# A change to a kernel

A Trainium2 kernel in Tile for eight cores. Each change is traced through the code before it is run; then its result is given, and at the end why.

## The kernel

This version passes the check below. Parts that the changes do not touch are left out, as marked.

~~~python
import concourse.bass as bass
from concourse import mybir
from concourse.kernels.custom_comms.mesh import (
    tile_mesh_allgather_device,
    tile_mesh_alltoall_device,
)
BF = mybir.dt.bfloat16
F16 = mybir.dt.float16
F32 = mybir.dt.float32
AF = mybir.ActivationFunctionType
ALU = mybir.AluOpType
AX = mybir.AxisListType
GROUPS = [list(range(8))]
NB = 4
NC = 4
NT = NB * NC
def input_shard_spec():
    return {}
def kernel(tc, ins, outs):
    nc = tc.nc
    x_d = ins["L0_attn_hidden_states"][:, :, :].flatten_outer_dims()
    win = ins["L0_attn_in_proj_w"]
    cw = ins["L0_attn_conv_weight"]
    cb = ins["L0_attn_conv_bias"]
    dtb = ins["L0_attn_dt_bias"]
    alog = ins["L0_attn_A_log"]
    dD = ins["L0_attn_D"]
    nw_d = ins["L0_attn_norm_weight"]
    wo_d = ins["L0_attn_out_proj_w"]
    wres, wpre, wpost = ins["L0_ffn_W_res"], ins["L0_ffn_W_pre"], ins["L0_ffn_W_post"]
    hres, hpre, hpost = ins["L0_ffn_H_res_base"], ins["L0_ffn_H_pre_base"], ins["L0_ffn_H_post_base"]
    gate_d, wb_d = ins["L0_ffn_gate"], ins["L0_ffn_W_branch"]
    out = outs[0][:, :, :].flatten_outer_dims()
    pid = nc.partition_id()
    ch = pid // 2
    dh = pid % 2
    ds = bass.ds
    from contextlib import ExitStack
    es = ExitStack()
    with es, nc.allow_low_precision(reason="bf16 matmul operands"), nc.allow_non_contiguous_dma(reason="small parameter loads"):
        cp = es.enter_context(tc.sbuf_pool(name="const", bufs=1))
# ... lines 42 to 45 left out
        xr = ep.tile([128, NT, 1024], BF, name="xr")
        xTs = [cp.tile([128, 8, 512], BF, name=f"xT{b}") for b in range(NB)]
        wzT = cp.tile([128, 8, 512], BF, name="wzT")
        wxT = cp.tile([128, 8, 768], BF, name="wxT")
        w32T = cp.tile([128, 8, 32], BF, name="w32T")
        r2 = cp.tile([128, 4], F32, name="r2")
        mhalf = cp.tile([128, 4], F32, name="mhalf")
        nc.vector.memset(mhalf[:], -0.5)
        def bcast(ap_1d, n):
            return ap_1d.unsqueeze(0).to_broadcast([128, n])
        def load_w(dst, row0, n):
            for j in range(n):
                nc.sync.dma_start_transpose(out=dst[:, :, j * 128:(j + 1) * 128], in_=win[ds(row0 + j * 128, 128), :])
        rsa = cp.tile([128, NT], F32, name="rsa")
        mva = cp.tile([128, NT, 2], F32, name="mva")
        ves = {}
        def ln_stats(tt):
            src = xr[:, tt, :]
            st = wk.tile([128, 2, 6], F32, name="st", bufs=4)
            for i in range(2):
                nc.vector.bn_stats(out=st[:, i, :], in_=src[:, i * 512:(i + 1) * 512])
            mv, rs = mva[:, tt, :], rsa[:, tt:tt + 1]
            nc.vector.bn_aggr(out=mv, in_=st[:].rearrange("p a b -> p (a b)"))
            ve = wk.tile([128, 1], F32, name="ve", bufs=4)
            nc.vector.tensor_scalar(ve[:], mv[:, 1:2], 1e-5, None, ALU.add)
            nc.gpsimd.tensor_tensor(rs, ve[:], mhalf[:, 0:1], ALU.pow)
        def ln_apply(tt):
            src, mv, rs = xr[:, tt, :], mva[:, tt, :], rsa[:, tt:tt + 1]
            nb = wk.tile([128, 1], F32, name="nb", bufs=4)
            nc.vector.scalar_tensor_tensor(nb[:], mv[:, 0:1], -1.0, rs, ALU.mult, ALU.mult)
            nc.scalar.activation(src, src, AF.Identity, bias=nb[:], scale=rs)
        def ln_trans(tt):
            tp = ps.tile([128, 8, 128], BF, name="sp", bufs=2)
            for k in range(8):
                nc.tensor.transpose(tp[:, k, :], xr[:, tt, k * 128:(k + 1) * 128], ident[:])
            for eng, k0 in ((nc.vector.tensor_copy, 0), (nc.scalar.copy, 4)):
                eng(xTs[0][:, k0:k0 + 4, tt * 128:(tt + 1) * 128], tp[:, k0:k0 + 4, :])
        def ln_tile(tt):
            ln_stats(tt)
            ln_apply(tt)
            nc.sync.dma_start_transpose(out=xTs[tt // 4][:, :, tt % 4 * 128:(tt % 4 + 1) * 128], in_=xr[:, tt, :])
        hxs, szs = {}, {}
        def silu2(dst, p, scale):
            th = wk.tile([128, 512], F32, name="th", bufs=2)
            nc.scalar.activation(th[:], p, AF.Tanh, scale=scale)
            nc.vector.scalar_tensor_tensor(dst, th[:], 1.0, p, ALU.add, ALU.mult)
        def proj_z(b):
            sz = wk.tile([128, 4, 512], BF, name="sz", bufs=3)
            szs[b] = sz
            for c in range(4):
                p = ps.tile([128, 512], F32, name="mm", bufs=2)
                for k in range(8):
                    nc.tensor.matmul(p[:], lhsT=xTs[b][:, k, c * 128:c * 128 + 128], rhs=wzT[:, k, :], start=(k == 0), stop=(k == 7))
                silu2(sz[:, c, :], p[:], 0.5)
                yield
        def proj_x(b):
            hx = wk.tile([128, 6, 515], BF, name="hx", bufs=3)
            hxs[b] = hx
            nc.gpsimd.memset(hx[:, :, 0:3], 0.0)
            for a in (4, 5, 0, 1, 2, 3):
                p = ps.tile([128, 512], F32, name="mm", bufs=2)
                for k in range(8):
                    nc.tensor.matmul(p[:], lhsT=wxT[:, k, a * 128:(a + 1) * 128], rhs=xTs[b][:, k, :], start=(k == 0), stop=(k == 7))
                nc.scalar.copy(hx[:, a, 3:515], p[:])
                yield
        w32 = ep.tile([32, 1024], BF, name="w32")
        identf = cp.tile([128, 128], F32, name="identf")
        ident = cp.tile([128, 128], BF, name="ident")
        base_b = cp.tile([128, 24], BF, name="base_b")
        order = es.enter_context(ExitStack())
        order.enter_context(tc.manual_schedule(engines={mybir.EngineType.PE, mybir.EngineType.SP}))
        with tc.manual_schedule():
            for tt in range(4):
                nc.scalar.dma_start(out=xr[:, tt, :], in_=x_d[tt * 128:(tt + 1) * 128, :])
            load_w(wzT[:], pid * 512, 4)
            nc.gpsimd.memset(identf[:], 0.0)
            nc.gpsimd.affine_select(out=identf[:], in_=identf[:], compare_op=ALU.not_equal, fill=1.0, base=0, pattern=[[-1, 128]], channel_multiplier=1)
            nc.vector.tensor_copy(ident[:], identf[:])
            nc.gpsimd.dma_start(out=w32[24:32, :], in_=win[ds(10240 + pid * 8, 8), :])
            nc.gpsimd.dma_start(out=w32[0:8, :], in_=wres[ds(dh * 8, 8), :])
            nc.gpsimd.dma_start(out=w32[8:16, :], in_=wres[ds(8 - dh * 8, 8), :])
            nc.gpsimd.dma_start(out=w32[16:20, :], in_=wpre[:, :])
            nc.gpsimd.dma_start(out=w32[20:22, :], in_=wpost[ds(dh * 2, 2), :])
            nc.gpsimd.dma_start(out=w32[22:24, :], in_=wpost[ds(2 - dh * 2, 2), :])
            cwt = cp.tile([128, 6, 4], BF, name="cwt")
            nc.scalar.dma_start(out=cwt[:, 4, :], in_=cw[ds(4096 + pid * 128, 128), :])
            nc.scalar.dma_start(out=cwt[:, 5, :], in_=cw[ds(5120 + pid * 128, 128), :])
            cb_bc = cp.tile([128, 2], BF, name="cb_bc")
            nc.scalar.dma_start(out=cb_bc[:, 0:1], in_=cb[ds(4096 + pid * 128, 128)].unsqueeze(1))
            nc.scalar.dma_start(out=cb_bc[:, 1:2], in_=cb[ds(5120 + pid * 128, 128)].unsqueeze(1))
            nc.scalar.dma_start(out=cwt[:, 0:4, :], in_=cw[ds(pid * 512, 512), :].rearrange("(a p) k -> p a k", p=128))
            cb_row = cp.tile([1, 512], BF, name="cb_row")
            nc.scalar.dma_start(out=cb_row[:], in_=cb[ds(pid * 512, 512)].unsqueeze(0))
            dtb_b = cp.tile([128, 8], BF, name="dtb_b")
            nc.scalar.dma_start(out=dtb_b[:], in_=bcast(dtb[ds(pid * 8, 8)], 8))
            alog_b = cp.tile([128, 8], BF, name="alog_b")
            nc.scalar.dma_start(out=alog_b[:], in_=bcast(alog[ds(pid * 8, 8)], 8))
            dD_b = cp.tile([128, 8], BF, name="dD_b")
            nc.scalar.dma_start(out=dD_b[:], in_=bcast(dD[ds(pid * 8, 8)], 8))
            gate_b = cp.tile([128, 1], BF, name="gate_b")
            nc.scalar.dma_start(out=gate_b[:], in_=bcast(gate_d[:], 1))
            nw_c = cp.tile([128, 4], BF, name="nw_c")
            nc.scalar.dma_start(out=nw_c[:], in_=nw_d[ds(pid * 512, 512)].rearrange("(a p) -> p a", p=128))
            wb = cp.tile([128, 2, 256], BF, name="wb")
            nc.scalar.dma_start(out=wb[:], in_=wb_d[:, :].rearrange("(a p) c -> p a c", p=128))
            zg = proj_z(0)
            ln_stats(0)
            ln_stats(1)
            ln_apply(0)
            ln_trans(0)
            ln_stats(2)
            ln_apply(1)
            next(zg)
            ln_trans(1)
            ln_stats(3)
            ln_apply(2)
            next(zg)
            ln_trans(2)
            ln_apply(3)
            next(zg)
            ln_trans(3)
            for tt in range(4, 8):
                nc.sync.dma_start(out=xr[:, tt, :], in_=x_d[tt * 128:(tt + 1) * 128, :])
            load_w(wxT[:, :, 512:640], 8192 + pid * 128, 1)
            load_w(wxT[:, :, 640:768], 9216 + pid * 128, 1)
            load_w(wxT[:, :, 0:256], 4096 + pid * 512, 2)
            for tt in range(8, 12):
                nc.sync.dma_start(out=xr[:, tt, :], in_=x_d[tt * 128:(tt + 1) * 128, :])
            load_w(wxT[:, :, 256:512], 4096 + pid * 512 + 256, 2)
            for tt in range(12, NT):
                nc.sync.dma_start(out=xr[:, tt, :], in_=x_d[tt * 128:(tt + 1) * 128, :])
            nc.sync.dma_start_transpose(out=w32T[:], in_=w32[:])
            nc.gpsimd.dma_start(out=base_b[:, 0:8], in_=bcast(hres[ds(dh * 2, 2), :].flatten(), 8))
            nc.gpsimd.dma_start(out=base_b[:, 8:16], in_=bcast(hres[ds(2 - dh * 2, 2), :].flatten(), 8))
            nc.gpsimd.dma_start(out=base_b[:, 16:20], in_=bcast(hpre[:], 4))
            nc.gpsimd.dma_start(out=base_b[:, 20:22], in_=bcast(hpost[ds(dh * 2, 2)], 2))
            nc.gpsimd.dma_start(out=base_b[:, 22:24], in_=bcast(hpost[ds(2 - dh * 2, 2)], 2))
            next(zg)
        xnos = {}
        onesf = cp.tile([128, 128], F32, name="onesf")
        nc.vector.memset(onesf[:], 1.0)
        upperf = cp.tile([128, 128], F32, name="upperf")
        nc.gpsimd.affine_select(out=upperf[:], in_=onesf[:], compare_op=ALU.is_ge, fill=0.0, base=0, pattern=[[1, 128]], channel_multiplier=-1)
        ones1 = cp.tile([1, 128], BF, name="ones1")
        nc.vector.memset(ones1[:], 1.0)
        cwh = cp.tile([128, 24], BF, name="cwh")
        nc.vector.tensor_scalar(cwh[:], cwt[:].rearrange("p a k -> p (a k)"), 0.5, None, ALU.mult)
        cdiag = cp.tile([128, 6, 4, 128], BF, name="cdiag")
        identb = lambda n: ident[:].unsqueeze(1).to_broadcast([128, n, 128])
        for lo, hi, eng in ((16, 24, nc.vector), (0, 4, nc.gpsimd), (4, 8, nc.gpsimd), (8, 12, nc.gpsimd), (12, 16, nc.gpsimd)):
            eng.tensor_tensor(cdiag[:].rearrange("p a k c -> p (a k) c")[:, lo:hi, :], identb(hi - lo), cwh[:, lo:hi].unsqueeze(2).to_broadcast([128, hi - lo, 128]), ALU.mult)
        cbh = cp.tile([1, 512], BF, name="cbh")
        nc.vector.tensor_scalar(cbh[:], cb_row[:], 0.5, None, ALU.mult)
        cbf = cp.tile([128, 2], F32, name="cbf")
        nc.vector.tensor_scalar(cbf[:], cb_bc[:], 0.5, None, ALU.mult)
        ddiag = cp.tile([128, 8, 128], BF, name="ddiag")
        nc.gpsimd.tensor_tensor(ddiag[:], identb(8), dD_b[:].unsqueeze(2).to_broadcast([128, 8, 128]), ALU.mult)
        nwf = cp.tile([128, 4], F32, name="nwf")
        nc.vector.tensor_scalar(nwf[:], nw_c[:], 0.5, None, ALU.mult)
        dmask = cp.tile([128, 8], F32, name="dmask")
        nc.vector.tensor_reduce(dmask[:], identf[:].rearrange("p (q h) -> p h q", h=8), AX.X, ALU.add)
        cmask = cp.tile([128, 2], F32, name="cmask")
        nc.vector.tensor_reduce(cmask[:], identf[:].rearrange("p (g c h) -> p c g h", g=8, c=2), AX.XY, ALU.add)
        gsel = cp.tile([128, 8], F32, name="gsel")
        nc.vector.tensor_reduce(gsel[:], identf[:].rearrange("p (g e) -> p g e", g=8), AX.X, ALU.add)
        glo = cp.tile([128, 2], F32, name="glo")
        nc.vector.tensor_tensor(glo[:, 0:1], gsel[:, 0:1], gsel[:, 1:2], ALU.add)
        nc.vector.scalar_tensor_tensor(glo[:, 1:2], gsel[:, 2:3], -1.0, gsel[:, 3:4], ALU.mult, ALU.subtract)
        dm16 = cp.tile([64, 8, 128], F16, name="dm16")
        nc.vector.tensor_copy(dm16[:], dmask[0:64, :].unsqueeze(2).to_broadcast([64, 8, 128]))
        lE = cp.tile([128, NT, 128], F16, name="lE")
        nc.gpsimd.memset(lE[:, 0, :], 0.0)
        nc.gpsimd.affine_select(out=lE[:, 0, :], in_=lE[:, 0, :], compare_op=ALU.not_equal, fill=1.0, base=-64, pattern=[[-1, 64], [0, 2]], channel_multiplier=1)
        nc.vector.tensor_copy(lE[64:128, 1:NT, :], lE[64:128, 0, :].unsqueeze(1).to_broadcast([64, NT - 1, 128]))
        rEs = []
        em = cp.tile([128, 128], F16, name="em")
        nc.gpsimd.memset(em[:], 0.0)
        nc.gpsimd.affine_select(out=em[:], in_=em[:], compare_op=ALU.is_ge, fill=-60000.0, base=64, pattern=[[1, 64], [0, 2]], channel_multiplier=-1)
        for i in range(2):
            rE = cp.tile([128, 8, 128], F16, name=f"rE{i}")
            nc.vector.tensor_copy(rE[64:128], em[64:128, :].unsqueeze(1).to_broadcast([64, 8, 128]))
            rEs.append(rE)
        ecum = cp.tile([128, NT, 8], F32, name="ecum")
        dec = cp.tile([128, NT, 8], F32, name="dec")
        wvb = cp.tile([128, NT, 8], BF, name="wvb")
        V = cp.tile([64, 8, 128], F16, name="V")
        lgts = []
        def decays():
            dtp = ps.tile([128, NT, 32], F32, name="aux", bufs=1)
            for tt in range(NT):
                for k in range(8):
                    nc.tensor.matmul(dtp[:, tt, :], lhsT=xTs[tt // 4][:, k, tt % 4 * 128:(tt % 4 + 1) * 128], rhs=w32T[:, k, :], start=(k == 0), stop=(k == 7))
            yield
            lgt = cp.tile([128, NT, 24], F32, name="lgt")
            nc.vector.tensor_copy(lgt[:], dtp[:, :, 0:24])
            lgts.append(lgt)
            dtx = ep.tile([128, NT, 8], F32, name="dtx")
            nc.vector.tensor_tensor(dtx[:], dtp[:, :, 24:32], dtb_b[:].unsqueeze(1).to_broadcast([128, NT, 8]), ALU.add)
            dtv = ep.tile([128, NT, 8], F32, name="dtv")
            nc.scalar.activation(dtv[:], dtx[:], AF.Softplus)
            lnd = ep.tile([128, NT, 8], F32, name="lnd")
            nc.vector.tensor_scalar(lnd[:], dtv[:], 1e-19, None, ALU.max)
            nc.scalar.activation(lnd[:], lnd[:], AF.Ln)
            nc.vector.tensor_tensor(lnd[:], lnd[:], dtx[:], ALU.min)
            negA = cp.tile([128, 8], F32, name="negA")
            nc.scalar.activation(negA[:], alog_b[:], AF.Exp)
            av = ep.tile([128, NT, 8], F32, name="av")
            nc.vector.scalar_tensor_tensor(av[:], dtv[:], -1.0, negA[:].unsqueeze(1).to_broadcast([128, NT, 8]), ALU.mult, ALU.mult)
            nc.vector.tensor_scalar(av[:], av[:], -70.0, None, ALU.max)
            avf = av[:].rearrange("p t h -> p (t h)")
            lndf = lnd[:].rearrange("p t h -> p (t h)")
            a4 = wk.tile([128, 8, 4, 16], F32, name="y", bufs=2)
            nc.vector.tensor_copy(a4[:], av[:].rearrange("p (q c) h -> p q (c h)", c=2).unsqueeze(2).to_broadcast([128, 8, 4, 16]))
            l4 = wk.tile([128, 8, 4, 16], F32, name="S", bufs=2)
            nc.gpsimd.memset(l4[:], 0.0)
            nc.vector.tensor_scalar(l4[:, :, 2:4, :], lnd[:].rearrange("p (q c) h -> p q (c h)", c=2).unsqueeze(2).to_broadcast([128, 8, 2, 16]), -1.0, None, ALU.mult)
            for half in range(2):
                yield
                c4 = ps.tile([64, 4, 128], F32, name=("aux", "yd")[half], bufs=1)
                for j in range(4):
                    q = half * 4 + j
                    nc.tensor.matmul(c4[:, j, :], lhsT=a4[:, q, :, :].rearrange("p g e -> p (g e)"), rhs=upperf[:], start=True, stop=False)
                    nc.tensor.matmul(c4[:, j, :], lhsT=l4[:, q, :, :].rearrange("p g e -> p (g e)"), rhs=identf[:], start=False, stop=True)
                hi = wk.tile([64, 4, 128], F16, name="xs", bufs=2)
                nc.vector.tensor_copy(hi[:], c4[:])
                lo = wk.tile([64, 4, 128], F16, name="xw", bufs=2)
                nc.vector.tensor_tensor(lo[:], c4[:], hi[:], ALU.subtract)
                tv = wk.tile([64, 4, 128], F16, name="yn", bufs=2)
                nc.vector.tensor_scalar(tv[:], lo[:], gsel[0:64, 1:2], glo[0:64, 1:2], ALU.mult, ALU.add)
                nc.vector.scalar_tensor_tensor(V[:, half * 4:half * 4 + 4, :], hi[:], gsel[0:64, 0:1], tv[:], ALU.mult, ALU.add)
                nc.vector.tensor_scalar(tv[:], lo[:], gsel[0:64, 3:4], glo[0:64, 0:1], ALU.mult, ALU.add)
                nc.vector.scalar_tensor_tensor(tv[:], hi[:], gsel[0:64, 2:3], tv[:], ALU.mult, ALU.add)
                for c2 in range(2):
                    nc.vector.tensor_scalar(lE[0:64, half * 8:half * 8 + 8, :].rearrange("p (q c) s -> p q c s", c=2)[:, :, c2, :], tv[:], cmask[0:64, c2:c2 + 1], None, ALU.mult)
            yield
            cum = ps.tile([128, 128], F32, name="yo", bufs=1)
            nc.tensor.matmul(cum[:], lhsT=upperf[:], rhs=avf, start=True, stop=True)
            cums = ep.tile([128, 128], F32, name="cums")
            nc.vector.tensor_copy(cums[:], cum[:])
            nc.scalar.activation(ecum[:].rearrange("p t h -> p (t h)"), cums[:], AF.Exp)
            yield
            tot = ps.tile([128, 128], F32, name="xc", bufs=1)
            nc.tensor.matmul(tot[:], lhsT=onesf[:], rhs=avf, start=True, stop=True)
            nc.scalar.activation(dec[:].rearrange("p t h -> p (t h)"), tot[:], AF.Exp)
            wv = ep.tile([128, NT, 8], F32, name="wv")
            wvf = wv[:].rearrange("p t h -> p (t h)")
            nc.vector.tensor_tensor(wvf, tot[:], cums[:], ALU.subtract)
            nc.vector.tensor_tensor(wvf, wvf, lndf, ALU.add)
            nc.scalar.activation(wvb[:].rearrange("p t h -> p (t h)"), wvf, AF.Exp)
        bcs, gms, btoks, sends, recvs = {}, {}, {}, {}, {}
        def bc_conv(b):
            hx = hxs[b]
            bcT = []
            for a in (4, 5):
                p = ps.tile([128, 512], F32, name="mm", bufs=2)
                for k in range(4):
                    nc.tensor.matmul(p[:], lhsT=cdiag[:, a, k, :], rhs=hx[:, a, k:k + 512], start=(k == 0), stop=(k == 3))
                th = wk.tile([128, 512], F32, name="th", bufs=2)
                nc.scalar.activation(th[:], p[:], AF.Tanh, bias=cbf[:, a - 4:a - 3])
                nc.gpsimd.tensor_scalar(th[:], th[:], 1.0, None, ALU.add)
                t = wk.tile([128, 512], BF, name=f"bc{a}")
# ... lines 307 to 309 left out
        def bc_scores(b):
            BT, CT = bcs[b]
            gp = ps.tile([128, 4, 128], F32, name="yo", bufs=1)
            for c in range(4):
                nc.tensor.matmul(gp[:, c, :], lhsT=BT[:, c * 128:(c + 1) * 128], rhs=CT[:, c * 128:(c + 1) * 128], start=True, stop=True)
            gm = wk.tile([128, 4, 128], BF, name="gm")
            nc.vector.tensor_tensor(gm[:], gp[:], upperf[:].unsqueeze(1).to_broadcast([128, 4, 128]), ALU.mult)
            gms[b] = gm
        def bc_tok(b):
            BT, CT = bcs[b]
            bt = ps.tile([128, 4, 128], BF, name="aux", bufs=1)
            for c in range(3):
                nc.tensor.transpose(bt[:, c, :], BT[:, c * 128:(c + 1) * 128], ident[:])
            btok = wk.tile([128, 3, 128], BF, name="btok")
            nc.scalar.copy(btok[:], bt[:, 0:3, :])
            btoks[b] = btok
        xss, Es, yns, Ss, Sbs, xws = {}, {}, {}, {}, {}, {}
        def p1(t):
# ... lines 328 to 333 left out
            E = wk.tile([128, 8, 128], BF, name="E", bufs=2)
            for hf in range(2):
                sp = ps.tile([128, 512], F32, name="sp", bufs=2)
# ... lines 337 to 339 left out
            xc = ps.tile([128, 512], F32, name="xc", bufs=1)
# ... lines 341 to 344 left out
            xs = wk.tile([128, 512], BF, name="xs", bufs=2)
            silu2(xs[:], xc[:], 1.0)
            xss[t] = xs
            if c < 3:
                xw = wk.tile([128, 512], BF, name="xw", bufs=2)
                nc.gpsimd.tensor_tensor(xw[:].rearrange("p (h q) -> p h q", h=8), xs[:].rearrange("p (h q) -> p h q", h=8), wvb[:, t, :].unsqueeze(2).to_broadcast([128, 8, 64]), ALU.mult)
                xws[t] = xw
        def pm(t):
            E = Es[t]
            nc.vector.tensor_tensor(E[:], E[:], gms[t // 4][:, t % 4, :].unsqueeze(1).to_broadcast([128, 8, 128]), ALU.mult)
        def p2(t):
            b, c = t // 4, t % 4
            BT, CT = bcs[b]
            E, xs = Es[t], xss[t]
            y = wk.tile([128, 512], F32, name="y", bufs=2)
            if c > 0:
                yo = ps.tile([128, 512], F32, name="yo", bufs=1)
                nc.tensor.matmul(yo[:], lhsT=CT[:, c * 128:(c + 1) * 128], rhs=Sbs[t - 1][:], start=True, stop=True)
                nc.vector.tensor_tensor(y[:].rearrange("p (h q) -> p h q", h=8), yo[:].rearrange("p (h q) -> p h q", h=8), ecum[:, t, :].unsqueeze(2).to_broadcast([128, 8, 64]), ALU.mult)
            yd = ps.tile([128, 512], F32, name="yd", bufs=1)
# ... lines 365 to 371 left out
            sq = wk.tile([128, 512], BF, name="sq", bufs=1)
            ss = wk.tile([128, 1], F32, name="ss", bufs=4)
            nc.scalar.activation(sq[:], y[:], AF.Square, accum_out=ss[:])
            rs = wk.tile([128, 1], F32, name="rsg", bufs=4)
            nc.gpsimd.tensor_scalar(rs[:], ss[:], 1.0 / 512, 1e-5, ALU.mult, ALU.add)
            nc.gpsimd.tensor_tensor(rs[:], rs[:], mhalf[:, 0:1], ALU.pow)
            yn = wk.tile([128, 512], BF, name="yn", bufs=2)
            nc.vector.scalar_tensor_tensor(yn[:], y[:], rs[:], szs[b][:, c, :], ALU.mult, ALU.mult)
            yns[t] = yn
        def p2s(t):
# ... lines 382 to 384 left out
            dS = ps.tile([128, 512], F32, name="yo", bufs=1)
            nc.tensor.matmul(dS[:], lhsT=btoks[b][:, c, :], rhs=xws[t][:], start=True, stop=True)
            Sn = wk.tile([128, 512], F32, name="S", bufs=2)
            if c == 0:
                nc.scalar.copy(Sn[:], dS[:])
            else:
                Sd = wk.tile([128, 512], F32, name="Sd", bufs=1)
# ... lines 392 to 394 left out
            Sb = wk.tile([128, 512], BF, name="Sb", bufs=2)
            nc.gpsimd.tensor_copy(Sb[:], Sn[:])
            Sbs[t] = Sb
        def p3(t):
            b, c = t // 4, t % 4
            if c == 0:
                sends[b] = late.tile([128, 8, 4, 128], BF, name="send", bufs=1)
            send, yn = sends[b], yns[t]
            tp = ps.tile([128, 4, 128], BF, name="aux", bufs=1)
# ... lines 404 to 408 left out
            if c == 3:
                recv = cp.tile([128, 8, 512], BF, name=f"xT{b}")
# ... lines 411 to 413 left out
        Pg = cp.tile([128, 4, 2, 4], BF, name="Pg")
        pq = cp.tile([128, 4, 2, 4], BF, name="pq")
        idg = cp.tile([128, 128], BF, name="idg")
        def ffn_mix():
            gs = cp.tile([128, 1], F32, name="gs")
# ... lines 419 to 421 left out
            g1 = cp.tile([128, 1], F32, name="g1")
            nc.vector.tensor_scalar(g1[:], gs[:], -1.0, 1.0, ALU.mult, ALU.add)
            nc.vector.tensor_scalar(idg[:], ident[:], g1[:], None, ALU.mult)
            L = cp.tile([128, 4, 24], F32, name="L")
            for b in range(NB):
                xn = cp.tile([128, 1024], BF, name=f"xno{b}")
# ... lines 428 to 430 left out
            r2a = cp.tile([128, NT], F32, name="r2a")
# ... lines 432 to 439 left out
            pp = cp.tile([128, 4, 2, 4], F32, name="pp")
            pv = L[:, :, 16:24].rearrange("p b (w n) -> p b w n", w=2)
            mx = cp.tile([128, 4, 2], F32, name="mx")
# ... lines 443 to 445 left out
            sm = cp.tile([128, 4, 2], F32, name="sm")
# ... lines 447 to 451 left out
            Z = cp.tile([128, 4, 4, 4], F32, name="Z")
            zs = [128, 4, 4, 4]
            nc.vector.tensor_scalar(Z[:], L[:, :, 0:16].rearrange("p b (i j) -> p b i j", i=4), 10.0, None, ALU.mult)
            m4 = cp.tile([128, 4, 4], F32, name="m4")
            s4 = cp.tile([128, 4, 4], F32, name="s4")
            P = cp.tile([128, 4, 4, 4], F32, name="P")
# ... lines 458 to 480 left out
        def ffn_out(b):
            xn = xnos[b]
            xp = ps.tile([128, 2, 2, 128], F32, name="mm", bufs=2)
            dgp = cp.tile([128, 2, 4, 128], BF, name="dgp", bufs=1)
# ... lines 485 to 490 left out
            dgm = cp.tile([128, 2, 4, 128], BF, name="dg", bufs=1)
            nc.vector.tensor_tensor(dgm[:].rearrange("p i n t -> p (i n) t"), identb(8), Pg[:, b, :, :].rearrange("p i n -> p (i n)").unsqueeze(2).to_broadcast([128, 8, 128]), ALU.mult)
            xpT = cp.tile([128, 2, 2, 128], BF, name="xpT", bufs=1)
            nc.scalar.copy(xpT[:], xp[:])
            gp = ps.tile([128, 512], F32, name="mm", bufs=2)
            for i in range(2):
                o = gp[:, i * 256:(i + 1) * 256]
                for n in range(4):
                    nc.tensor.matmul(o, lhsT=dgm[:, i, n, :], rhs=xn[:, n * 256:(n + 1) * 256], start=(n == 0), stop=False)
                nc.tensor.matmul(o, lhsT=idg[:], rhs=xn[:, ds(dh * 512 + i * 256, 256)], start=False, stop=False)
                for a in range(2):
                    nc.tensor.matmul(o, lhsT=xpT[:, i, a, :], rhs=wb[:, a, :], start=False, stop=(a == 1))
            sg = cp.tile([128, 512], BF, name="sg", bufs=2)
            silu2(sg[:], gp[:], 0.5)
            sgs[b] = sg
            yield
        def load_wo():
            woT = late.tile([128, 32, 512], BF, name="woT")
            for j in range(4):
                nc.sync.dma_start_transpose(out=woT[:, :, j * 128:(j + 1) * 128], in_=wo_d[ds(dh * 512 + j * 128, 128), :])
            return woT
        outs_sb = {}
        def out_proj(b, keep):
            p = ps.tile([128, 512], F32, name="mm", bufs=2)
            recv = recvs[b]
            for kk in range(32):
                g, a = kk // 4, kk % 4
                nc.tensor.matmul(p[:], lhsT=recv[:, g, a * 128:(a + 1) * 128], rhs=woT[:, kk, :], start=(kk == 0), stop=(kk == 31))
                if kk % 8 == 7 and kk < 31:
                    yield
            if keep is None:
                outs_sb[b] = p[:]
                final(b)
            else:
                nc.scalar.copy(keep, p[:])
                outs_sb[b] = keep
            yield
        def final(b):
            xo = late.tile([128, 512], BF, name="xol", bufs=1)
            nc.gpsimd.dma_start(out=xo[:], in_=x_d[ds(ch * 128 + b * 512, 128), ds(dh * 512, 512)])
            t = wk.tile([128, 512], F32, name="th", bufs=2)
            nc.vector.scalar_tensor_tensor(t[:], outs_sb[b], 0.5, sgs[b][:], ALU.mult, ALU.mult)
            res = late.tile([128, 512], BF, name="res", bufs=1)
            nc.vector.tensor_tensor(res[:], t[:], xo[:], ALU.add)
            gat = cp.tile([128, 8, 512], BF, name=f"xT{b % 3}")
            tile_mesh_allgather_device(tc, gat[:], res[:], "R p f -> S p R f", replica_groups=GROUPS)
            nc.sync.dma_start(
                out=out[b * 512:(b + 1) * 512, :].rearrange("(c p) (h f) -> p c h f", p=128, h=2),
                in_=gat[:].rearrange("p (c h) f -> p c h f", h=2),
            )
        def late_work():
            ob = wk.tile([128, 3, 512], F32, name="hx", bufs=3)
            yield from out_proj(0, ob[:, 0, :])
            yield from out_proj(1, ob[:, 1, :])
            yield from ffn_out(0)
            final(0)
            yield from ffn_out(1)
            final(1)
            yield from ffn_out(2)
            yield from ffn_out(3)
            yield from out_proj(2, None)
        from itertools import chain
        def step(g, n=1):
            for _ in range(n):
                if next(g, "end") == "end":
                    return
        def drain(g):
            for _ in g:
                pass
        tail = iter(range(4, NT))
        for _ in proj_x(0):
            for tt in (next(tail, None), next(tail, None)):
                if tt is not None:
                    ln_tile(tt)
        fill = chain(proj_x(1), proj_z(1), proj_x(2), proj_z(2), proj_x(3), proj_z(3), late_work())
        dg_ = decays()
        mix = ffn_mix()
        step(dg_)
        step(fill, 3)
        step(mix)
        for _ in dg_:
            step(fill)
            step(mix)
        early_stack.close()
        late = es.enter_context(tc.sbuf_pool(name="late", bufs=1, reuse_waits="tile"))
        woT = load_wo()
        step(mix, 10)
        step(fill)
        bc_conv(0)
        p1(0)
        step(fill)
        bc_scores(0)
        bc_tok(0)
        pm(0)
        counts = [2, 2, 2, 2] + [2, 2, 2, 2] + [2, 2, 2, 3] + [3, 3, 3, 2]
        for t in range(NT):
            b, c = t // 4, t % 4
            n = counts[t]
            if c == 3 and b < 3:
                bc_conv(b + 1)
            if t < NT - 1:
                p1(t + 1)
            step(fill)
            n -= 1
            p2(t)
            if n > 0:
                step(fill)
                n -= 1
            p2s(t)
            if c == 3 and b < 3:
                bc_scores(b + 1)
            if t < NT - 1:
                pm(t + 1)
            if t > 0:
                p3(t - 1)
            step(fill, n)
            if c == 3 and b < 3:
                bc_tok(b + 1)
            step(mix, 10)
        step(fill)
        p3(NT - 1)
        drain(fill)
        drain(out_proj(3, None))
~~~

## The check

Each version is built for the chip and then run in the instruction-level simulator with its race detector on. The run must end, and the outputs must be finite and agree with the reference within bounds. A version can fail by a data race, a semaphore race, a deadlock, NaN or inf, wrong values, a read of memory that it has not written, or a refusal by the build. The simulator fills memory that was never written with NaN and refuses most reads of bytes that still belong to an earlier tile. Tile gives a tile its slot at its first write; tiles of one tag take their slots in the order in which the code first writes them, while other ready work may be reordered; a deadlock over slots is found when the kernel is built.

## Change 1, to the kernel above

~~~diff
--- before.py
+++ after.py
@@ -80,22 +80,22 @@
                 nc.tensor.transpose(tp[:, k, :], xr[:, tt, k * 128:(k + 1) * 128], ident[:])
             for eng, k0 in ((nc.vector.tensor_copy, 0), (nc.scalar.copy, 4)):
                 eng(xTs[0][:, k0:k0 + 4, tt * 128:(tt + 1) * 128], tp[:, k0:k0 + 4, :])
-        def ln_tile(tt):
-            ln_stats(tt)
-            ln_apply(tt)
+        def ln_out(tt):
             nc.sync.dma_start_transpose(out=xTs[tt // 4][:, :, tt % 4 * 128:(tt % 4 + 1) * 128], in_=xr[:, tt, :])
         hxs, szs = {}, {}
         def silu2(dst, p, scale):
             th = wk.tile([128, 512], F32, name="th", bufs=2)
             nc.scalar.activation(th[:], p, AF.Tanh, scale=scale)
             nc.vector.scalar_tensor_tensor(dst, th[:], 1.0, p, ALU.add, ALU.mult)
-        def proj_z(b):
+        def proj_z(b, split=False):
             sz = wk.tile([128, 4, 512], BF, name="sz", bufs=3)
             szs[b] = sz
             for c in range(4):
                 p = ps.tile([128, 512], F32, name="mm", bufs=2)
                 for k in range(8):
                     nc.tensor.matmul(p[:], lhsT=xTs[b][:, k, c * 128:c * 128 + 128], rhs=wzT[:, k, :], start=(k == 0), stop=(k == 7))
+                if split:
+                    yield
                 silu2(sz[:, c, :], p[:], 0.5)
                 yield
         def proj_x(b):
@@ -112,119 +112,179 @@
         identf = cp.tile([128, 128], F32, name="identf")
         ident = cp.tile([128, 128], BF, name="ident")
         base_b = cp.tile([128, 24], BF, name="base_b")
+        cwt = cp.tile([128, 6, 4], BF, name="cwt")
+        cb_bc = cp.tile([128, 2], BF, name="cb_bc")
+        cb_row = cp.tile([1, 512], BF, name="cb_row")
+        dtb_b = cp.tile([128, 8], BF, name="dtb_b")
+        alog_b = cp.tile([128, 8], BF, name="alog_b")
+        dD_b = cp.tile([128, 8], BF, name="dD_b")
+        gate_b = cp.tile([128, 1], BF, name="gate_b")
+        nw_c = cp.tile([128, 4], BF, name="nw_c")
+        wb = cp.tile([128, 2, 256], BF, name="wb")
+        onesf = cp.tile([128, 128], F32, name="onesf")
+        upperf = cp.tile([128, 128], F32, name="upperf")
+        ones1 = cp.tile([1, 128], BF, name="ones1")
+        cwh = cp.tile([128, 24], BF, name="cwh")
+        cdiag = cp.tile([128, 6, 4, 128], BF, name="cdiag")
+        cbh = cp.tile([1, 512], BF, name="cbh")
+        cbf = cp.tile([128, 2], F32, name="cbf")
+        ddiag = cp.tile([128, 8, 128], BF, name="ddiag")
+        nwf = cp.tile([128, 4], F32, name="nwf")
+        dmask = cp.tile([128, 8], F32, name="dmask")
+        cmask = cp.tile([128, 2], F32, name="cmask")
+        gsel = cp.tile([128, 8], F32, name="gsel")
+        glo = cp.tile([128, 2], F32, name="glo")
+        dm16 = cp.tile([64, 8, 128], F16, name="dm16")
+        lE = cp.tile([128, NT, 128], F16, name="lE")
+        em = cp.tile([128, 128], F16, name="em")
+        rEs = [cp.tile([128, 8, 128], F16, name=f"rE{i}") for i in range(2)]
+        identb = lambda n: ident[:].unsqueeze(1).to_broadcast([128, n, 128])
+        xnos = {}
+        def cdiag_part(eng, lo, hi):
+            eng.tensor_tensor(cdiag[:].rearrange("p a k c -> p (a k) c")[:, lo:hi, :], identb(hi - lo), cwh[:, lo:hi].unsqueeze(2).to_broadcast([128, hi - lo, 128]), ALU.mult)
+        def small_loads():
+            nc.gpsimd.dma_start(out=cwt[:, 4, :], in_=cw[ds(4096 + pid * 128, 128), :])
+            yield
+            nc.gpsimd.dma_start(out=cwt[:, 5, :], in_=cw[ds(5120 + pid * 128, 128), :])
+            yield
+            nc.gpsimd.dma_start(out=cb_bc[:, 0:1], in_=cb[ds(4096 + pid * 128, 128)].unsqueeze(1))
+            yield
+            nc.gpsimd.dma_start(out=cb_bc[:, 1:2], in_=cb[ds(5120 + pid * 128, 128)].unsqueeze(1))
+            yield
+            nc.gpsimd.dma_start(out=cwt[:, 0:4, :], in_=cw[ds(pid * 512, 512), :].rearrange("(a p) k -> p a k", p=128))
+            yield
+            nc.gpsimd.dma_start(out=cb_row[:], in_=cb[ds(pid * 512, 512)].unsqueeze(0))
+            yield
+            nc.gpsimd.dma_start(out=dtb_b[:], in_=bcast(dtb[ds(pid * 8, 8)], 8))
+            yield
+            nc.gpsimd.dma_start(out=alog_b[:], in_=bcast(alog[ds(pid * 8, 8)], 8))
+            yield
+            nc.gpsimd.dma_start(out=base_b[:, 0:8], in_=bcast(hres[ds(dh * 2, 2), :].flatten(), 8))
+            yield
+            nc.gpsimd.dma_start(out=base_b[:, 8:16], in_=bcast(hres[ds(2 - dh * 2, 2), :].flatten(), 8))
+            yield
+            nc.gpsimd.dma_start(out=base_b[:, 16:20], in_=bcast(hpre[:], 4))
+            yield
+            nc.gpsimd.dma_start(out=base_b[:, 20:22], in_=bcast(hpost[ds(dh * 2, 2)], 2))
+            yield
+            nc.gpsimd.dma_start(out=base_b[:, 22:24], in_=bcast(hpost[ds(2 - dh * 2, 2)], 2))
+            yield
+            nc.gpsimd.dma_start(out=dD_b[:], in_=bcast(dD[ds(pid * 8, 8)], 8))
+            yield
+            nc.gpsimd.dma_start(out=gate_b[:], in_=bcast(gate_d[:], 1))
+            yield
+            nc.gpsimd.dma_start(out=nw_c[:], in_=nw_d[ds(pid * 512, 512)].rearrange("(a p) -> p a", p=128))
+            yield
+            nc.gpsimd.dma_start(out=wb[:], in_=wb_d[:, :].rearrange("(a p) c -> p a c", p=128))
+            yield
+        def pool_consts():
+            for a in range(4):
+                cdiag_part(nc.gpsimd, a * 4, a * 4 + 4)
+                yield
+            for h in range(0, 8, 4):
+                nc.gpsimd.tensor_tensor(ddiag[:, h:h + 4, :], identb(4), dD_b[:, h:h + 4].unsqueeze(2).to_broadcast([128, 4, 128]), ALU.mult)
+                yield
+            for h in range(0, 8, 4):
+                nc.gpsimd.tensor_copy(dm16[:, h:h + 4, :], dmask[0:64, h:h + 4].unsqueeze(2).to_broadcast([64, 4, 128]))
+                yield
+            for q in range(1, NT, 3):
+                nc.gpsimd.tensor_copy(lE[64:128, q:q + 3, :], lE[64:128, 0, :].unsqueeze(1).to_broadcast([64, 3, 128]))
+                yield
+            for rE in rEs:
+                for h in range(0, 8, 4):
+                    nc.gpsimd.tensor_copy(rE[64:128, h:h + 4, :], em[64:128, :].unsqueeze(1).to_broadcast([64, 4, 128]))
+                    yield
         order = es.enter_context(ExitStack())
         order.enter_context(tc.manual_schedule(engines={mybir.EngineType.PE, mybir.EngineType.SP}))
         with tc.manual_schedule():
             for tt in range(4):
                 nc.scalar.dma_start(out=xr[:, tt, :], in_=x_d[tt * 128:(tt + 1) * 128, :])
             load_w(wzT[:], pid * 512, 4)
+            for tt in range(4, 8):
+                nc.sync.dma_start(out=xr[:, tt, :], in_=x_d[tt * 128:(tt + 1) * 128, :])
+            load_w(wxT[:, :, 512:640], 8192 + pid * 128, 1)
+            load_w(wxT[:, :, 640:768], 9216 + pid * 128, 1)
+            load_w(wxT[:, :, 0:128], 4096 + pid * 512, 1)
+            for tt in range(8, 12):
+                nc.sync.dma_start(out=xr[:, tt, :], in_=x_d[tt * 128:(tt + 1) * 128, :])
+            load_w(wxT[:, :, 128:512], 4096 + pid * 512 + 128, 3)
+            for tt in range(12, NT):
+                nc.sync.dma_start(out=xr[:, tt, :], in_=x_d[tt * 128:(tt + 1) * 128, :])
+            nc.sync.dma_start_transpose(out=w32T[:], in_=w32[:])
+            nc.vector.memset(onesf[:], 1.0)
+            nc.vector.memset(ones1[:], 1.0)
             nc.gpsimd.memset(identf[:], 0.0)
             nc.gpsimd.affine_select(out=identf[:], in_=identf[:], compare_op=ALU.not_equal, fill=1.0, base=0, pattern=[[-1, 128]], channel_multiplier=1)
-            nc.vector.tensor_copy(ident[:], identf[:])
+            nc.gpsimd.affine_select(out=upperf[:], in_=onesf[:], compare_op=ALU.is_ge, fill=0.0, base=0, pattern=[[1, 128]], channel_multiplier=-1)
             nc.gpsimd.dma_start(out=w32[24:32, :], in_=win[ds(10240 + pid * 8, 8), :])
             nc.gpsimd.dma_start(out=w32[0:8, :], in_=wres[ds(dh * 8, 8), :])
             nc.gpsimd.dma_start(out=w32[8:16, :], in_=wres[ds(8 - dh * 8, 8), :])
             nc.gpsimd.dma_start(out=w32[16:20, :], in_=wpre[:, :])
             nc.gpsimd.dma_start(out=w32[20:22, :], in_=wpost[ds(dh * 2, 2), :])
             nc.gpsimd.dma_start(out=w32[22:24, :], in_=wpost[ds(2 - dh * 2, 2), :])
-            cwt = cp.tile([128, 6, 4], BF, name="cwt")
-            nc.scalar.dma_start(out=cwt[:, 4, :], in_=cw[ds(4096 + pid * 128, 128), :])
-            nc.scalar.dma_start(out=cwt[:, 5, :], in_=cw[ds(5120 + pid * 128, 128), :])
-            cb_bc = cp.tile([128, 2], BF, name="cb_bc")
-            nc.scalar.dma_start(out=cb_bc[:, 0:1], in_=cb[ds(4096 + pid * 128, 128)].unsqueeze(1))
-            nc.scalar.dma_start(out=cb_bc[:, 1:2], in_=cb[ds(5120 + pid * 128, 128)].unsqueeze(1))
-            nc.scalar.dma_start(out=cwt[:, 0:4, :], in_=cw[ds(pid * 512, 512), :].rearrange("(a p) k -> p a k", p=128))
-            cb_row = cp.tile([1, 512], BF, name="cb_row")
-            nc.scalar.dma_start(out=cb_row[:], in_=cb[ds(pid * 512, 512)].unsqueeze(0))
-            dtb_b = cp.tile([128, 8], BF, name="dtb_b")
-            nc.scalar.dma_start(out=dtb_b[:], in_=bcast(dtb[ds(pid * 8, 8)], 8))
-            alog_b = cp.tile([128, 8], BF, name="alog_b")
-            nc.scalar.dma_start(out=alog_b[:], in_=bcast(alog[ds(pid * 8, 8)], 8))
-            dD_b = cp.tile([128, 8], BF, name="dD_b")
-            nc.scalar.dma_start(out=dD_b[:], in_=bcast(dD[ds(pid * 8, 8)], 8))
-            gate_b = cp.tile([128, 1], BF, name="gate_b")
-            nc.scalar.dma_start(out=gate_b[:], in_=bcast(gate_d[:], 1))
-            nw_c = cp.tile([128, 4], BF, name="nw_c")
-            nc.scalar.dma_start(out=nw_c[:], in_=nw_d[ds(pid * 512, 512)].rearrange("(a p) -> p a", p=128))
-            wb = cp.tile([128, 2, 256], BF, name="wb")
-            nc.scalar.dma_start(out=wb[:], in_=wb_d[:, :].rearrange("(a p) c -> p a c", p=128))
-            zg = proj_z(0)
+            nc.vector.tensor_copy(ident[:], identf[:])
+            nc.vector.tensor_reduce(dmask[:], identf[:].rearrange("p (q h) -> p h q", h=8), AX.X, ALU.add)
+            nc.vector.tensor_reduce(cmask[:], identf[:].rearrange("p (g c h) -> p c g h", g=8, c=2), AX.XY, ALU.add)
+            nc.vector.tensor_reduce(gsel[:], identf[:].rearrange("p (g e) -> p g e", g=8), AX.X, ALU.add)
+            nc.vector.tensor_tensor(glo[:, 0:1], gsel[:, 0:1], gsel[:, 1:2], ALU.add)
+            nc.vector.scalar_tensor_tensor(glo[:, 1:2], gsel[:, 2:3], -1.0, gsel[:, 3:4], ALU.mult, ALU.subtract)
+            loads, consts, zg = small_loads(), pool_consts(), proj_z(0, True)
+            def one(g):
+                return next(g, "end") != "end"
             ln_stats(0)
             ln_stats(1)
+            one(loads)
             ln_apply(0)
+            ln_stats(2)
+            one(loads)
+            ln_apply(1)
             ln_trans(0)
-            ln_stats(2)
-            ln_apply(1)
-            next(zg)
+            ln_stats(3)
+            one(loads)
+            ln_apply(2)
             ln_trans(1)
-            ln_stats(3)
-            ln_apply(2)
-            next(zg)
+            one(zg)
+            ln_apply(3)
             ln_trans(2)
-            ln_apply(3)
-            next(zg)
             ln_trans(3)
+            nc.gpsimd.memset(em[:], 0.0)
+            nc.gpsimd.affine_select(out=em[:], in_=em[:], compare_op=ALU.is_ge, fill=-60000.0, base=64, pattern=[[1, 64], [0, 2]], channel_multiplier=-1)
+            nc.gpsimd.memset(lE[:, 0, :], 0.0)
+            nc.gpsimd.affine_select(out=lE[:, 0, :], in_=lE[:, 0, :], compare_op=ALU.not_equal, fill=1.0, base=-64, pattern=[[-1, 64], [0, 2]], channel_multiplier=1)
             for tt in range(4, 8):
-                nc.sync.dma_start(out=xr[:, tt, :], in_=x_d[tt * 128:(tt + 1) * 128, :])
-            load_w(wxT[:, :, 512:640], 8192 + pid * 128, 1)
-            load_w(wxT[:, :, 640:768], 9216 + pid * 128, 1)
-            load_w(wxT[:, :, 0:256], 4096 + pid * 512, 2)
-            for tt in range(8, 12):
-                nc.sync.dma_start(out=xr[:, tt, :], in_=x_d[tt * 128:(tt + 1) * 128, :])
-            load_w(wxT[:, :, 256:512], 4096 + pid * 512 + 256, 2)
-            for tt in range(12, NT):
-                nc.sync.dma_start(out=xr[:, tt, :], in_=x_d[tt * 128:(tt + 1) * 128, :])
-            nc.sync.dma_start_transpose(out=w32T[:], in_=w32[:])
-            nc.gpsimd.dma_start(out=base_b[:, 0:8], in_=bcast(hres[ds(dh * 2, 2), :].flatten(), 8))
-            nc.gpsimd.dma_start(out=base_b[:, 8:16], in_=bcast(hres[ds(2 - dh * 2, 2), :].flatten(), 8))
-            nc.gpsimd.dma_start(out=base_b[:, 16:20], in_=bcast(hpre[:], 4))
-            nc.gpsimd.dma_start(out=base_b[:, 20:22], in_=bcast(hpost[ds(dh * 2, 2)], 2))
-            nc.gpsimd.dma_start(out=base_b[:, 22:24], in_=bcast(hpost[ds(2 - dh * 2, 2)], 2))
-            next(zg)
-        xnos = {}
-        onesf = cp.tile([128, 128], F32, name="onesf")
-        nc.vector.memset(onesf[:], 1.0)
-        upperf = cp.tile([128, 128], F32, name="upperf")
-        nc.gpsimd.affine_select(out=upperf[:], in_=onesf[:], compare_op=ALU.is_ge, fill=0.0, base=0, pattern=[[1, 128]], channel_multiplier=-1)
-        ones1 = cp.tile([1, 128], BF, name="ones1")
-        nc.vector.memset(ones1[:], 1.0)
-        cwh = cp.tile([128, 24], BF, name="cwh")
-        nc.vector.tensor_scalar(cwh[:], cwt[:].rearrange("p a k -> p (a k)"), 0.5, None, ALU.mult)
-        cdiag = cp.tile([128, 6, 4, 128], BF, name="cdiag")
-        identb = lambda n: ident[:].unsqueeze(1).to_broadcast([128, n, 128])
-        for lo, hi, eng in ((16, 24, nc.vector), (0, 4, nc.gpsimd), (4, 8, nc.gpsimd), (8, 12, nc.gpsimd), (12, 16, nc.gpsimd)):
-            eng.tensor_tensor(cdiag[:].rearrange("p a k c -> p (a k) c")[:, lo:hi, :], identb(hi - lo), cwh[:, lo:hi].unsqueeze(2).to_broadcast([128, hi - lo, 128]), ALU.mult)
-        cbh = cp.tile([1, 512], BF, name="cbh")
-        nc.vector.tensor_scalar(cbh[:], cb_row[:], 0.5, None, ALU.mult)
-        cbf = cp.tile([128, 2], F32, name="cbf")
-        nc.vector.tensor_scalar(cbf[:], cb_bc[:], 0.5, None, ALU.mult)
-        ddiag = cp.tile([128, 8, 128], BF, name="ddiag")
-        nc.gpsimd.tensor_tensor(ddiag[:], identb(8), dD_b[:].unsqueeze(2).to_broadcast([128, 8, 128]), ALU.mult)
-        nwf = cp.tile([128, 4], F32, name="nwf")
-        nc.vector.tensor_scalar(nwf[:], nw_c[:], 0.5, None, ALU.mult)
-        dmask = cp.tile([128, 8], F32, name="dmask")
-        nc.vector.tensor_reduce(dmask[:], identf[:].rearrange("p (q h) -> p h q", h=8), AX.X, ALU.add)
-        cmask = cp.tile([128, 2], F32, name="cmask")
-        nc.vector.tensor_reduce(cmask[:], identf[:].rearrange("p (g c h) -> p c g h", g=8, c=2), AX.XY, ALU.add)
-        gsel = cp.tile([128, 8], F32, name="gsel")
-        nc.vector.tensor_reduce(gsel[:], identf[:].rearrange("p (g e) -> p g e", g=8), AX.X, ALU.add)
-        glo = cp.tile([128, 2], F32, name="glo")
-        nc.vector.tensor_tensor(glo[:, 0:1], gsel[:, 0:1], gsel[:, 1:2], ALU.add)
-        nc.vector.scalar_tensor_tensor(glo[:, 1:2], gsel[:, 2:3], -1.0, gsel[:, 3:4], ALU.mult, ALU.subtract)
-        dm16 = cp.tile([64, 8, 128], F16, name="dm16")
-        nc.vector.tensor_copy(dm16[:], dmask[0:64, :].unsqueeze(2).to_broadcast([64, 8, 128]))
-        lE = cp.tile([128, NT, 128], F16, name="lE")
-        nc.gpsimd.memset(lE[:, 0, :], 0.0)
-        nc.gpsimd.affine_select(out=lE[:, 0, :], in_=lE[:, 0, :], compare_op=ALU.not_equal, fill=1.0, base=-64, pattern=[[-1, 64], [0, 2]], channel_multiplier=1)
-        nc.vector.tensor_copy(lE[64:128, 1:NT, :], lE[64:128, 0, :].unsqueeze(1).to_broadcast([64, NT - 1, 128]))
-        rEs = []
-        em = cp.tile([128, 128], F16, name="em")
-        nc.gpsimd.memset(em[:], 0.0)
-        nc.gpsimd.affine_select(out=em[:], in_=em[:], compare_op=ALU.is_ge, fill=-60000.0, base=64, pattern=[[1, 64], [0, 2]], channel_multiplier=-1)
-        for i in range(2):
-            rE = cp.tile([128, 8, 128], F16, name=f"rE{i}")
-            nc.vector.tensor_copy(rE[64:128], em[64:128, :].unsqueeze(1).to_broadcast([64, 8, 128]))
-            rEs.append(rE)
+                ln_stats(tt)
+                one(loads)
+                one(loads)
+                one(zg)
+                if tt > 4:
+                    ln_apply(tt - 1)
+                one(zg)
+            ln_apply(7)
+            for tt in range(4, 8):
+                ln_out(tt)
+            xg = proj_x(0)
+            for tt in range(8, NT):
+                ln_stats(tt)
+                one(loads)
+                one(loads)
+                if tt == 9:
+                    nc.vector.tensor_scalar(cwh[:], cwt[:].rearrange("p a k -> p (a k)"), 0.5, None, ALU.mult)
+                    cdiag_part(nc.vector, 16, 24)
+                    nc.vector.tensor_scalar(cbh[:], cb_row[:], 0.5, None, ALU.mult)
+                    nc.vector.tensor_scalar(cbf[:], cb_bc[:], 0.5, None, ALU.mult)
+                if tt > 9:
+                    one(consts)
+                one(xg)
+                if tt > 8:
+                    ln_apply(tt - 1)
+                    ln_out(tt - 1)
+            ln_apply(NT - 1)
+            ln_out(NT - 1)
+            nc.vector.tensor_scalar(nwf[:], nw_c[:], 0.5, None, ALU.mult)
+            while one(xg):
+                pass
+        while one(consts):
+            pass
         ecum = cp.tile([128, NT, 8], F32, name="ecum")
         dec = cp.tile([128, NT, 8], F32, name="dec")
         wvb = cp.tile([128, NT, 8], BF, name="wvb")
@@ -557,11 +617,6 @@
         def drain(g):
             for _ in g:
                 pass
-        tail = iter(range(4, NT))
-        for _ in proj_x(0):
-            for tt in (next(tail, None), next(tail, None)):
-                if tt is not None:
-                    ln_tile(tt)
         fill = chain(proj_x(1), proj_z(1), proj_x(2), proj_z(2), proj_x(3), proj_z(3), late_work())
         dg_ = decays()
         mix = ffn_mix()
~~~

### Trace

1. The diff in order, without judgement.
   - `ln_tile` becomes `ln_out`: only the transposing DMA from `xr` to `xTs`.
   - `proj_z` gains `split`, an extra `yield` between the matmuls into tag `mm` and `silu2`.
   - Many `cp.tile` lines move up. Generators `small_loads` (17 DMAs, now on gpsimd) and `pool_consts` are added.
   - On SP, the loads of `xr` 4 to 15, the `wxT` loads and the `w32T` transpose move up behind `load_w(wzT...)`.
   - `onesf`, `ones1`, `upperf`, `dmask`, `cmask`, `gsel`, `glo`, `em` and `lE[:, 0]` move into the manual block.
   - The layer-norm loops for tiles 4 to 15, `zg` and `xg` are interleaved there. The old constant block and the `tail` loop go.

2. `proj_z(0, True)`, by hand. There are 8 yields. The call after `ln_trans(1)` issues the matmuls for c=0, which read `xTs[0]` columns 0 to 127; `ln_trans(0)` wrote these. The loop tt 4 to 7 makes 8 more calls: silu c0, matmul c1, silu c1, matmul c2, silu c2, matmul c3, silu c3, end. Matmul c1 comes after `ln_trans(3)`. Are columns 128 to 511 written by then? Yes, `ln_trans(1)`, `(2)` and `(3)` precede it. The ninth call returns the "end" default and raises nothing. One `mm` tile is held between yields, against `bufs=2`, and no other `mm` tile is requested in that gap.

3. `proj_x(0)` as `xg`. Six yields: calls at tt 8 to 13 issue a = 4, 5, 0, 1, 2, 3, and a call at 14 ends it. All of `wxT` must be written under that name first: columns 512:640, 640:768, 0:128, then 128:512 (three blocks of 128), which makes 768. All are earlier in the text, and `wzT` too. `xTs[0]` is complete. The trailing `while one(xg)` finds it finished.

4. Layer norm for tiles 4 to 15. At tt=4 only the statistics run; at tt=5 `ln_apply(4)`; at 7 `ln_apply(6)`; then `ln_apply(7)` and `ln_out(4..7)`. In the second loop tt=9 does `ln_apply(8)` and `ln_out(8)`, tt=15 does 14, and the last lines do 15. Every `xr` slice is loaded, given its statistics, applied and transposed in that order. `st` and `ve` are consumed within `ln_stats`, so their four slots rotate without a held tile.

5. `small_loads`. Three calls in the prologue, 8 in tt 4 to 7 (total 11), then 13 after tt=8, 15 after tt=9, 17 after tt=10. At tt=9 `cwh` reads `cwt` (loads 1, 2, 5), `cbh` reads `cb_row` (6) and `cbf` reads `cb_bc` (3, 4): all issued. `nwf` reads `nw_c` (16) after the loop. `base_b`, `dtb_b`, `alog_b`, `gate_b` and `wb` are all among the 17. These are plain or broadcast copies without a dtype change, and the Trainium skill's DMA page lets the GpSimd queue issue those.

6. `pool_consts`. Calls at tt 10 to 15 make cdiag parts 0 to 3 and both ddiag halves; `cwh`, written at tt=9, and `dD_b` (load 14, also at tt=9) are ready. `dm16` reads `dmask`; the `lE` copies start at q = 1, 4, 7, 10, 13, three each, so 1 to 15 are covered; `rE` reads `em`. Operands are SBUF only, so no GpSimd access to PSUM arises. `cdiag` 16:24 comes from vector at tt=9. These places all close.

7. Constants on vector and gpsimd. `nc.vector.memset(onesf[:], 1.0)` precedes the `affine_select` that makes `upperf`; `identf` precedes `ident`, `dmask`, `cmask` and `gsel`; `ident` precedes `ln_trans(0)`. `lE[:, 0, :]` and `em` are filled before the first `consts` call. Nothing here is read early.

8. The moved transpose. The old text has the six `nc.gpsimd.dma_start(out=w32[...])` lines first and `nc.sync.dma_start_transpose(out=w32T[:], in_=w32[:])` much later. The new text places that transpose directly after the loads of `xr[12..15]`, and only below it, after `affine_select(out=upperf...)`, come
   `nc.gpsimd.dma_start(out=w32[24:32, :], ...)` and the five others, rows 0:8, 8:16, 16:20, 20:22, 22:24.
   Question: could the transpose still wait for those six DMAs, since they sit on a different queue? Tile draws its dependencies from the access history in traced order. At the transpose `w32` has no writer, so no read-after-write edge can be drawn. The six later writes get a write-after-read edge on the transpose instead, which fixes the wrong order.

9. Does another line write `w32` earlier? It is made by `w32 = ep.tile([32, 1024], BF, name="w32")`, after `ep`'s omitted setup lines, and everything printed from there to the transpose is visible: generator definitions, `xr` loads, `load_w` into `wzT` and `wxT`. `small_loads` does not name `w32`, and its first call is later anyway. So all 32 by 1024 elements are read unwritten. No slot has been given either, since a tile gets its slot at its first write.

10. What follows. If execution were to continue, `w32T` would hold NaN and `decays()` would feed it to `dtp` through `rhs=w32T[:, k, :]`, poisoning `lgt` and `dtx`. The read itself comes before that. A slot wait that never ends is another imaginable form: the writers of `w32` stand behind the reader, while the reader stands before the slot is given. The root in each form is a read of a tile that nothing has written.

11. Weighing. The interleaved generators, the tile counts and the constants close. The transpose of `w32` ahead of all its writers does not, and it holds on every schedule because the dependency edges themselves carry that order. The forecast is a read of never-written memory, met before any NaN reaches an output; a build stop over the slot is the lesser possibility.

Verdict before the run: it reads memory that it has not written, or goes out of bounds (chance of passing: 3 in 100).

### Result

The version read memory that it had not written, or went out of bounds.

~~~text
concourse.bass_interp.WorkerFailure: Worker process crashed during simulation: 1 (exit code 1), 2 (exit code 1), 3 (exit code 1), 4 (exit code 1), 5 (exit code 1), 6 (exit code 1), 7 (exit code 1), 8 (exit code 1)
Worker 1 raised RuntimeError: Attempt to read data for sbuf tensor w32_126 (id: 18) accessed memory that's uninitialized
(The other workers' errors are in this exception's `raised`, and on stderr.)
~~~

## Trying a fix

Steps 8 and 9 found this fault. The message's `w32_126` is the tile `w32`, read by the `w32T` transpose before its six GpSimd DMAs. The printed error is worker 1's; workers 1 to 8 all crashed. The transpose must follow the sixth write, rows 22:24, so Tile can draw the edges.

~~~diff
--- before.py
+++ after.py
@@ -211,5 +211,4 @@
             for tt in range(12, NT):
                 nc.sync.dma_start(out=xr[:, tt, :], in_=x_d[tt * 128:(tt + 1) * 128, :])
-            nc.sync.dma_start_transpose(out=w32T[:], in_=w32[:])
             nc.vector.memset(onesf[:], 1.0)
             nc.vector.memset(ones1[:], 1.0)
@@ -223,4 +222,5 @@
             nc.gpsimd.dma_start(out=w32[20:22, :], in_=wpost[ds(dh * 2, 2), :])
             nc.gpsimd.dma_start(out=w32[22:24, :], in_=wpost[ds(2 - dh * 2, 2), :])
+            nc.sync.dma_start_transpose(out=w32T[:], in_=w32[:])
             nc.vector.tensor_copy(ident[:], identf[:])
             nc.vector.tensor_reduce(dmask[:], identf[:].rearrange("p (q h) -> p h q", h=8), AX.X, ALU.add)
~~~

Rows 0 to 31 now have writers before the read, so the transpose waits for all six DMAs. It stays on SP, ahead of `ln_out(4)`, and those DMAs need nothing from later SP work, so no cycle arises. No tile or space is added. The remaining risk is a second fault in the interleaved manual order, such as the Pool copies from `em[64:128]` and `lE[64:128, 0, :]`, hidden so far; the counts in steps 2 to 7 speak against one. Chance of passing: 88 in 100.

The patched version passed the check.

The pass confirms that the transpose, traced below all six loads of `w32`, leaves no unwritten read and no deadlock; the patched version was not run on a chip. This cures the fault, since the transpose now waits for data it needs. Its early place in SP's order is kept, because no line between its old and new place issues work on SP; only its place in the traced order against the six loads changes. A place further down, still before `decays()`, would also order it. Neither hunk was tested alone.

## Why change 1 failed

The deciding rule is that a read waits only for writes traced before it. It comes from Tile's access history and the order of the code. Before the change the same transpose stood below the six loads, which gave it its waits across queues. A chip (not run) would be harmed: `w32T` would hold stale bytes, and `decays()` multiplies by them.

The trace in hindsight. The verdict before the run was right.

Step 8 decided it: the transpose stands above all six writers, so "no read-after-write edge can be drawn". Step 9 closed the way out by finding no earlier write of `w32`. Both hold.

The result settles step 10's doubt about "a slot wait that never ends": the build finished and the simulator stopped at the read, before NaN reached `dtp`. The patched version's pass bears out steps 2 to 7 in the simulator, since the generators and counts were left as they were.

Recounted and holding: 8 yields in `proj_z`, ended by the ninth call; 17 small loads, at 3, 11, 13, 15 and 17; `lE` copies from 1, 4, 7, 10 and 13, covering 1 to 15.

Step 5's "without a dtype change" rests on input dtypes that are not printed; nothing turned on it.

To carry over. When a change moves reads up in a Tile kernel, such as a block of one queue's DMAs, check for each moved read that every write of the data it needs, on other queues and engines too, still stands above it, since only writes traced earlier give it a wait.
